# A change to a kernel

A Trainium2 kernel in Tile for eight cores. Each change is traced through the code before it is run; then its result is given, and at the end why.

## The inputs

From the reference program:

~~~python
kernel_name = 'mk_adj_preln_d4_adj_64_9318b7'
~~~

The reference program's inputs, by name, type and shape, before any split over the cores:

~~~text
x: bfloat16 [4096, 64]
adj: bfloat16 [4096, 4096]
L0_gnn_t: bfloat16 [1]
L1_gnn_W: bfloat16 [2, 128, 64]
L2_gnn_weight: bfloat16 [64, 64]
L2_gnn_bias: bfloat16 [64]
L3_gnn_t: bfloat16 [1]
L3_gnn_B: bfloat16 [64, 64]
L3_gnn_W1: bfloat16 [65, 256]
L3_gnn_b1: bfloat16 [256]
L3_gnn_W2: bfloat16 [256, 64]
L3_gnn_b2: bfloat16 [64]
~~~

## The kernel

This version passes the check below.

~~~python
import concourse.bass as bass
from concourse import mybir
BF = mybir.dt.bfloat16
F32 = mybir.dt.float32
I16 = mybir.dt.int16
ACT = mybir.ActivationFunctionType
OP = mybir.AluOpType
N = 4096
D = 64
P = 128
NT = 4
NB = 32
ROWS = 512
def input_shard_spec():
    return {
        "x": (("core_a", "core_b", "hbm"), None),
        "adj": (("core_a", "core_b", "hbm"), None),
    }
def kernel(tc, ins, outs):
    nc = tc.nc
    from contextlib import ExitStack
    with ExitStack() as st:
        big = st.enter_context(tc.sbuf_pool(name="big", bufs=1))
        sm = st.enter_context(tc.sbuf_pool(name="sm", bufs=1))
        ps_tp = st.enter_context(tc.psum_pool(name="ps_tp", bufs=2))
        ps_acc = st.enter_context(tc.psum_pool(name="ps_acc", bufs=1))
        ps_z = st.enter_context(tc.psum_pool(name="ps_z", bufs=1))
        ps_s = st.enter_context(tc.psum_pool(name="ps_s", bufs=3))
        def t_(shape, dt, name):
            return sm.tile(shape, dt, name=name)
        a_nat = [big.tile([P, NT, 512], BF, name=f"a_nat{c}") for c in range(8)]
        at = [big.tile([P, 4, ROWS], BF, name=f"at{c}") for c in range(8)]
        msk = [big.tile([P, 4, ROWS], BF, name=f"msk{c}") for c in range(8)]
        w = [big.tile([P, 4, ROWS], I16, name=f"w{c}") for c in range(8)]
        def atb(b):
            return at[b // 4][:, b % 4, :]
        xb = t_([P, NT, D], BF, "xb")
        nc.sync.dma_start(out=xb[:], in_=ins["x"].rearrange("(t p) d -> p t d", p=P))
        adj_r = ins["adj"].rearrange("(t p) j -> p t j", p=P)
        for c in range(8):
            nc.sync.dma_start(out=a_nat[c][:], in_=adj_r[:, :, c * 512 : (c + 1) * 512])
        W = ins["L1_gnn_W"]
        wa, wb = [], []
        for k in range(2):
            wa_k = t_([P, D], BF, f"wa{k}")
            wb_k = t_([P, 2, D], BF, f"wb{k}")
            nc.gpsimd.memset(wb_k[:], 0.0)
            for h in range(2):
                nc.scalar.dma_start(out=wa_k[h * D : (h + 1) * D, :], in_=W[k, 0:D, :])
                nc.scalar.dma_start(out=wb_k[h * D : (h + 1) * D, h, :], in_=W[k, D : 2 * D, :])
            wa.append(wa_k)
            wb.append(wb_k)
        w2s = t_([P, D], BF, "w2s")
        b2i = t_([D, 2, D], BF, "b2i")
        w1s = t_([P, 2, 256], BF, "w1s")
        nc.gpsimd.memset(w1s[:], 0.0)
        for h in range(2):
            nc.sync.dma_start(out=w2s[h * D : (h + 1) * D, :], in_=ins["L2_gnn_weight"][:, :])
            nc.sync.dma_start(out=b2i[:, h, :], in_=ins["L3_gnn_B"][:, :])
            nc.sync.dma_start(out=w1s[h * D : (h + 1) * D, h, :], in_=ins["L3_gnn_W1"][0:D, :])
        l2b = t_([P, D], BF, "l2b")
        nc.sync.dma_start(out=l2b[:], in_=ins["L2_gnn_bias"][:].partition_broadcast(P))
        l3b2 = t_([P, D], BF, "l3b2")
        nc.sync.dma_start(out=l3b2[:], in_=ins["L3_gnn_b2"][:].partition_broadcast(P))
        w2m = t_([P, 2, D], BF, "w2m")
        nc.sync.dma_start(out=w2m[:], in_=ins["L3_gnn_W2"].rearrange("(k p) d -> p k d", p=P))
        w1t = t_([P, 2], BF, "w1t")
        nc.sync.dma_start(out=w1t[:], in_=ins["L3_gnn_W1"][D, :].rearrange("(k p) -> p k", p=P))
        b1 = t_([P, 2], BF, "b1")
        nc.sync.dma_start(out=b1[:], in_=ins["L3_gnn_b1"].rearrange("(k p) -> p k", p=P))
        tt = t_([P, 1], BF, "tt")
        nc.sync.dma_start(out=tt[:], in_=ins["L3_gnn_t"][:].partition_broadcast(P))
        ident = t_([P, P], BF, "ident")
        nc.gpsimd.memset(ident[:], 0.0)
        nc.gpsimd.affine_select(out=ident[:], in_=ident[:], compare_op=OP.not_equal, fill=1.0, base=0,
                                pattern=[[-1, P]], channel_multiplier=1)
        eps = t_([P, 1], F32, "eps")
        nc.vector.memset(eps[:], 1e-5)
        tri = t_([P, P], BF, "tri")
        nc.gpsimd.memset(tri[:], -128.0)
        nc.gpsimd.affine_select(out=tri[:], in_=tri[:], compare_op=OP.is_gt, fill=0.0, base=0,
                                pattern=[[-1, P]], channel_multiplier=1)
        nc.gpsimd.affine_select(out=tri[:], in_=tri[:], compare_op=OP.not_equal, fill=12800.0, base=0,
                                pattern=[[-1, P]], channel_multiplier=1)
        csel = t_([P, 8, 32], BF, "csel")
        nc.gpsimd.memset(csel[:], 0.0)
        nc.gpsimd.affine_select(out=csel[:], in_=csel[:], compare_op=OP.not_equal, fill=1.0, base=0,
                                pattern=[[1, 8], [-1, 32]], channel_multiplier=0)
        later = t_([P, NB, P], BF, "later")
        nc.gpsimd.memset(later[:], -128.0)
        for q in range(4):
            sl = later[32 * q : 32 * q + 32, :, :]
            nc.gpsimd.affine_select(out=sl, in_=sl, compare_op=OP.is_gt, fill=0.0, base=q,
                                    pattern=[[-1, NB], [0, P]], channel_multiplier=4)
        ones32 = t_([P, 32], BF, "ones32")
        nc.vector.memset(ones32[:], 1.0)
        id2 = t_([P, D], BF, "id2")
        nc.vector.tensor_copy(id2[0:D, :], ident[0:D, 0:D])
        nc.vector.tensor_copy(id2[D:P, :], ident[D:P, D:P])
        nrs_sel = t_([P, 1], F32, "nrs_sel")
        nc.vector.memset(nrs_sel[:], -1.0 / 32.0)
        def ln_relu(xr, h, tag):
            stats = t_([P, NT, 6], F32, f"st_{tag}")
            mv = t_([P, NT, 2], F32, f"mv_{tag}")
            rel = t_([P, NT, D], F32, f"rel_{tag}")
            std = t_([P, NT], F32, f"std_{tag}")
            rstd = t_([P, NT], F32, f"rstd_{tag}")
            for t in range(NT):
                nc.vector.bn_stats(stats[:, t, :], xr[:, t, :])
            for t in range(NT):
                nc.vector.bn_aggr(mv[:, t, :], stats[:, t, :])
            nc.scalar.activation(std[:], mv[:, :, 1], ACT.Sqrt, bias=eps[:])
            for t in range(NT):
                nc.vector.tensor_scalar(rel[:, t, :], xr[:, t, :], mv[:, t, 0:1], 0.0, OP.subtract, OP.max)
            nc.vector.reciprocal(rstd[:], std[:])
            nc.vector.tensor_tensor(h[:], rel[:], rstd[:].unsqueeze(2).to_broadcast([P, NT, D]), OP.mult)
        def transpose_local(h, tag):
            pt = ps_z.tile([P, 2, P], BF, name="zt")
            for k in range(2):
                nc.tensor.transpose(pt[:, k, :], h[:, 2 * k : 2 * k + 2, :].rearrange("p t d -> p (t d)"), ident[:])
            hT = t_([P, 2, P], BF, f"hT_{tag}")
            nc.vector.tensor_copy(hT[:], pt[:])
            return hT
        def aggregate(hall, mov):
            acc = ps_acc.tile([P, ROWS], F32, name="acc")
            for b in range(NB):
                o = (b % 2) * D
                nc.tensor.matmul(acc[o : o + D, :], lhsT=hall[:, b // 4, (b % 4) * D : (b % 4 + 1) * D], rhs=mov(b),
                                 start=(b < 2), stop=(b >= NB - 2))
            return acc
        def evac_acc(acc, tag):
            a = t_([P, ROWS], BF, f"agg_{tag}")
            nc.vector.tensor_copy(a[:, 0:256], acc[:, 0:256])
            nc.scalar.copy(a[:, 256:512], acc[:, 256:512])
            return a
        xf = t_([P, NT, D], F32, "xf")
        nc.vector.tensor_copy(xf[:], xb[:])
        h0 = t_([P, NT, D], BF, "h0")
        ln_relu(xf, h0, "0")
        xr1 = t_([P, NT, D], F32, "xr1")
        nc.vector.scalar_tensor_tensor(xr1[:], h0[:], -0.1, xf[:], OP.mult, OP.add)
        h1 = t_([P, NT, D], BF, "h1")
        ln_relu(xr1, h1, "1")
        all1 = t_([P, 8, NT * D], BF, "all1")
        all0 = t_([P, 8, NT * D], BF, "all0")
        ally = t_([P, 8, NT * D], BF, "ally")
        all2 = t_([P, 8, NT * D], BF, "all2")
        all3 = t_([P, 8, NT * D], BF, "all3")
        allo = t_([P, 8, NT * D], BF, "allo")
        cc = st.enter_context(tc.collective(
            replica_groups=[list(range(8))],
            shared_outs=[all1[:], all0[:], ally[:], all2[:], all3[:], allo[:]], sems=6))
        def gather(k, dst, src):
            inc = cc.remote_dma_broadcast_einops(dst[:], src[:].rearrange("p t d -> p (t d)"), remote_sem=cc.sems[k],
                                                 repeat="R p f -> S p R f")
            cc.wait_inc(cc.sems[k], inc, acquire=[dst[:]])
        gather(1, all1, h1)
        gather(0, all0, h0)
        for c in range(8):
            for half in range(2):
                pt = ps_tp.tile([P, 2, ROWS], BF, name="pt")
                for u in range(2):
                    bl = half * 2 + u
                    for t in range(NT):
                        nc.tensor.transpose(pt[:, u, t * P : (t + 1) * P], a_nat[c][:, t, bl * P : (bl + 1) * P], ident[:])
                nc.vector.tensor_copy(at[c][:, half * 2 : half * 2 + 2, :], pt[:])
        h1T = transpose_local(h1, "1")
        def hop(k, hall, hT, tag):
            acc = aggregate(hall, atb)
            a = evac_acc(acc, tag)
            z = ps_z.tile([P, NT, D], F32, name="zt")
            for t in range(NT):
                nc.tensor.matmul(z[:, t, :], lhsT=hT[:, t // 2, :], rhs=wb[k][:, t % 2, :], start=True, stop=False)
                nc.tensor.matmul(z[:, t, :], lhsT=a[:, t * P : (t + 1) * P], rhs=wa[k][:], start=False, stop=True)
            return z
        z1 = hop(0, all1, h1T, "1")
        y1 = t_([P, NT, D], BF, "y1")
        nc.scalar.activation(y1[:], z1[:], ACT.Tanh)
        gather(2, ally, y1)
        y1T = transpose_local(y1, "y1")
        z2 = hop(1, ally, y1T, "2")
        y2 = t_([P, NT, D], F32, "y2")
        nc.scalar.activation(y2[:], z2[:], ACT.Tanh)
        xr2 = t_([P, NT, D], F32, "xr2")
        nc.vector.tensor_tensor(xr2[:], xr1[:], y2[:], OP.add)
        h2 = t_([P, NT, D], BF, "h2")
        ln_relu(xr2, h2, "2")
        gather(3, all2, h2)
        xr2b = t_([P, NT, D], F32, "xr2b")
        nc.vector.tensor_tensor(xr2b[:], xr2[:], l2b[:].unsqueeze(1).to_broadcast([P, NT, D]), OP.add)
        for c in range(8):
            nc.vector.tensor_scalar(msk[c][:], at[c][:], 0.0, None, OP.not_equal)
        cnt_ps = ps_s.tile([P, ROWS], F32, name="s")
        for b in range(NB):
            q, g = b % 4, b // 4
            nc.tensor.matmul(cnt_ps[32 * q : 32 * q + 32, :], lhsT=csel[:, g, :], rhs=msk[g][:, q, :],
                             start=(g == 0), stop=(g == 7))
        cnt = t_([P, ROWS], BF, "cnt")
        nc.vector.tensor_copy(cnt[:], cnt_ps[:])
        for b in range(NB):
            s = ps_s.tile([P, ROWS], F32, name="s")
            nc.tensor.matmul(s[:], lhsT=tri[:], rhs=msk[b // 4][:, b % 4, :], start=True, stop=False)
            nc.tensor.matmul(s[:], lhsT=later[:, b, :], rhs=cnt[:], start=False, stop=True)
            dst = w[b // 4][:, b % 4, :]
            if b % 2:
                nc.vector.tensor_scalar(dst, s[:], 0.0, None, OP.max)
            else:
                nc.scalar.activation(dst, s[:], ACT.Relu)
        acc = aggregate(all2, lambda b: w[b // 4][:, b % 4, :].bitcast(BF))
        a = evac_acc(acc, "w")
        z3 = ps_z.tile([P, NT, D], F32, name="zt")
        for t in range(NT):
            nc.tensor.matmul(z3[:, t, :], lhsT=a[:, t * P : (t + 1) * P], rhs=w2s[:], start=True, stop=True)
        xr3 = t_([P, NT, D], F32, "xr3")
        nc.vector.scalar_tensor_tensor(xr3[:], z3[:], float(2.0**27), xr2b[:], OP.mult, OP.add)
        h3 = t_([P, NT, D], BF, "h3")
        ln_relu(xr3, h3, "3")
        gather(4, all3, h3)
        acc0 = aggregate(all0, atb)
        a0 = evac_acc(acc0, "0")
        z0 = ps_z.tile([P, NT, D], F32, name="zt")
        for t in range(NT):
            nc.tensor.matmul(z0[:, t, :], lhsT=a0[:, t * P : (t + 1) * P], rhs=id2[:], start=True, stop=True)
        prod = t_([P, NT, D], F32, "prod")
        nc.vector.tensor_tensor(prod[:], z0[:], h0[:], OP.mult)
        outer = t_([P, NT], F32, "outer")
        nc.vector.tensor_reduce(outer[:], prod[:], axis=mybir.AxisListType.X, op=OP.add)
        rowc = t_([P, NT], F32, "rowc")
        nc.vector.tensor_scalar(rowc[:], outer[:], -0.01, 1.0, OP.mult, OP.add)
        rs_ps = ps_s.tile([P, ROWS], F32, name="s")
        for b in range(NB):
            q, g = b % 4, b // 4
            nc.tensor.matmul(rs_ps[32 * q : 32 * q + 32, :], lhsT=ones32[:], rhs=atb(b), start=(g == 0), stop=(g == 7))
        rs = t_([P, ROWS], F32, "rs")
        nc.vector.tensor_copy(rs[:], rs_ps[:])
        nrs_ps = ps_z.tile([P, NT], F32, name="zt")
        for t in range(NT):
            nc.tensor.matmul(nrs_ps[:, t : t + 1], lhsT=rs[:, t * P : (t + 1) * P], rhs=nrs_sel[:], start=True, stop=True)
        nrs = t_([P, NT], F32, "nrs")
        nc.vector.tensor_copy(nrs[:], nrs_ps[:])
        h3T = transpose_local(h3, "3")
        hs = t_([P, NT, D], BF, "hs")
        nc.vector.tensor_tensor(hs[:], h3[:], nrs[:].unsqueeze(2).to_broadcast([P, NT, D]), OP.mult)
        hsT = transpose_local(hs, "hs")
        bt_ps = ps_z.tile([P, D], BF, name="zt")
        nc.tensor.transpose(bt_ps[:], b2i[:].rearrange("p h d -> p (h d)"), ident[0:D, 0:D])
        bts = t_([P, D], BF, "bts")
        nc.vector.tensor_copy(bts[:], bt_ps[:])
        btz = t_([P, 2, D], BF, "btz")
        nc.vector.memset(btz[:], 0.0)
        for h in range(2):
            nc.vector.tensor_copy(btz[h * D : (h + 1) * D, h, :], bts[h * D : (h + 1) * D, :])
        b1f = t_([P, 2], F32, "b1f")
        nc.vector.tensor_tensor(b1f[:], w1t[:], tt[:].to_broadcast([P, 2]), OP.mult)
        nc.vector.tensor_tensor(b1f[:], b1f[:], b1[:], OP.add)
        hid = t_([P, 2, 2, 2, P], BF, "hid")
        for k in range(2):
            hp = ps_s.tile([P, 2, 2, P], F32, name="s")
            for par in range(2):
                nc.tensor.matmul(hp[:, par, :, :], lhsT=w1s[:, par, k * P : (k + 1) * P], rhs=h3T[:], start=True, stop=True)
            nc.scalar.activation(hid[:, k, :, :, :], hp[:], ACT.Tanh, bias=b1f[:, k : k + 1])
        xr4 = t_([P, NT, D], F32, "xr4")
        nc.vector.tensor_tensor(xr4[:], xr3[:], l3b2[:].unsqueeze(1).to_broadcast([P, NT, D]), OP.add)
        nc.vector.tensor_tensor(xr4[:], xr4[:], rowc[:].unsqueeze(2).to_broadcast([P, NT, D]), OP.add)
        acc3 = aggregate(all3, atb)
        a3 = evac_acc(acc3, "3")
        z4 = ps_z.tile([P, NT, D], F32, name="zt")
        for t in range(NT):
            for k in range(2):
                nc.tensor.matmul(z4[:, t, :], lhsT=hid[:, k, t % 2, t // 2, :], rhs=w2m[:, k, :], start=(k == 0), stop=False)
            nc.tensor.matmul(z4[:, t, :], lhsT=hsT[:, t // 2, :], rhs=btz[:, t % 2, :], start=False, stop=False)
            nc.tensor.matmul(z4[:, t, :], lhsT=a3[:, t * P : (t + 1) * P], rhs=bts[:], start=False, stop=True)
        fin = t_([P, NT, D], BF, "fin")
        nc.vector.tensor_tensor(fin[:], z4[:], xr4[:], OP.add)
        gather(5, allo, fin)
        nc.sync.dma_start(out=outs[0].rearrange("(r t p) d -> p (r t) d", p=P, t=NT),
                          in_=allo[:].rearrange("p r (t d) -> p (r t) d", t=NT))
~~~

## The check

Each version is built for the chip and then run in the instruction-level simulator with its race detector on. The run must end, and the outputs must be finite and agree with the reference within bounds. A version can fail by a data race, a semaphore race, a deadlock, NaN or inf, wrong values, a read of memory that it has not written, or a refusal by the build. The simulator fills memory that was never written with NaN and refuses most reads of bytes that still belong to an earlier tile. Tile gives a tile its slot at its first write; tiles of one tag take their slots in the order in which the code first writes them, while other ready work may be reordered; a deadlock over slots is found when the kernel is built.

## Change 1, to the kernel above

~~~diff
--- before.py
+++ after.py
@@ -5,6 +5,7 @@
 I16 = mybir.dt.int16
 ACT = mybir.ActivationFunctionType
 OP = mybir.AluOpType
+ENG = mybir.EngineType
 N = 4096
 D = 64
 P = 128
@@ -21,39 +22,153 @@
     from contextlib import ExitStack
     with ExitStack() as st:
         big = st.enter_context(tc.sbuf_pool(name="big", bufs=1))
+        nat = st.enter_context(tc.sbuf_pool(name="nat", bufs=3))
         sm = st.enter_context(tc.sbuf_pool(name="sm", bufs=1))
-        ps_tp = st.enter_context(tc.psum_pool(name="ps_tp", bufs=2))
         ps_acc = st.enter_context(tc.psum_pool(name="ps_acc", bufs=1))
         ps_z = st.enter_context(tc.psum_pool(name="ps_z", bufs=1))
-        ps_s = st.enter_context(tc.psum_pool(name="ps_s", bufs=3))
+        ps_s = st.enter_context(tc.psum_pool(name="ps_s", bufs=6))
         def t_(shape, dt, name):
             return sm.tile(shape, dt, name=name)
-        a_nat = [big.tile([P, NT, 512], BF, name=f"a_nat{c}") for c in range(8)]
         at = [big.tile([P, 4, ROWS], BF, name=f"at{c}") for c in range(8)]
         msk = [big.tile([P, 4, ROWS], BF, name=f"msk{c}") for c in range(8)]
         w = [big.tile([P, 4, ROWS], I16, name=f"w{c}") for c in range(8)]
         def atb(b):
             return at[b // 4][:, b % 4, :]
+        st.enter_context(tc.manual_schedule(engines={ENG.PE, ENG.Activation, ENG.DVE, ENG.Pool, ENG.SP}))
         xb = t_([P, NT, D], BF, "xb")
-        nc.sync.dma_start(out=xb[:], in_=ins["x"].rearrange("(t p) d -> p t d", p=P))
+        nc.scalar.dma_start(out=xb[:], in_=ins["x"].rearrange("(t p) d -> p t d", p=P))
+        nc.scalar.preload_act_table(ACT.Tanh)
         adj_r = ins["adj"].rearrange("(t p) j -> p t j", p=P)
-        for c in range(8):
+        a_nat = [None] * 8
+        def load_adj(c):
+            a_nat[c] = nat.tile([P, NT, 512], BF, name="a_nat")
             nc.sync.dma_start(out=a_nat[c][:], in_=adj_r[:, :, c * 512 : (c + 1) * 512])
+        ident = t_([P, P], BF, "ident")
+        nc.gpsimd.memset(ident[:], 0.0)
+        nc.gpsimd.affine_select(out=ident[:], in_=ident[:], compare_op=OP.not_equal, fill=1.0, base=0,
+                                pattern=[[-1, P]], channel_multiplier=1)
+        wab = t_([P, 2, D], BF, "wab")
+        wbb = t_([P, 2, 2, D], BF, "wbb")
+        nc.vector.memset(wbb[:], 0.0)
+        csel = t_([P, 8, 32], BF, "csel")
+        nc.gpsimd.memset(csel[:], 0.0)
+        nc.gpsimd.affine_select(out=csel[:], in_=csel[:], compare_op=OP.not_equal, fill=1.0, base=0,
+                                pattern=[[1, 8], [-1, 32]], channel_multiplier=0)
+        oneh = t_([P, 8, P], BF, "oneh")
+        w1s = t_([P, 2, 256], BF, "w1s")
+        ones32 = t_([P, 32], BF, "ones32")
+        nc.vector.memset(ones32[:], 1.0)
+        nrs_sel = t_([P, 1], F32, "nrs_sel")
+        nc.vector.memset(nrs_sel[:], -1.0 / 32.0)
+        for c in range(3):
+            load_adj(c)
+        def ln_relu(xr, h, tag):
+            stats = t_([P, NT, 6], F32, f"st_{tag}")
+            mv = t_([P, NT, 2], F32, f"mv_{tag}")
+            rel = t_([P, NT, D], F32, f"rel_{tag}")
+            rstd = t_([P, NT], F32, f"rstd_{tag}")
+            for t in range(NT):
+                nc.vector.bn_stats(stats[:, t, :], xr[:, t, :])
+            for t in range(NT):
+                nc.vector.bn_aggr(mv[:, t, :], stats[:, t, :])
+            nc.gpsimd.tensor_scalar(rstd[:], mv[:, :, 1], 1e-5, -0.5, OP.add, OP.pow)
+            for t in range(NT):
+                nc.vector.tensor_scalar(rel[:, t, :], xr[:, t, :], mv[:, t, 0:1], 0.0, OP.subtract, OP.max)
+            nc.vector.tensor_tensor(h[:], rel[:], rstd[:].unsqueeze(2).to_broadcast([P, NT, D]), OP.mult)
+        def transpose_local(h, tag):
+            pt = ps_z.tile([P, 2, P], BF, name="zt")
+            for k in range(2):
+                nc.tensor.transpose(pt[:, k, :], h[:, 2 * k : 2 * k + 2, :].rearrange("p t d -> p (t d)"), ident[:])
+            hT = t_([P, 2, P], BF, f"hT_{tag}")
+            nc.scalar.copy(hT[:], pt[:])
+            return hT
+        def agg_chunk(acc, c, hall, mov):
+            for b in range(4 * c, 4 * c + 4):
+                o = (b % 2) * D
+                nc.tensor.matmul(acc[o : o + D, :], lhsT=hall[:, b // 4, (b % 4) * D : (b % 4 + 1) * D], rhs=mov(b),
+                                 start=(b < 2), stop=(b >= NB - 2))
+        def aggregate(hall, mov):
+            acc = ps_acc.tile([P, ROWS], F32, name="acc")
+            for c in range(8):
+                agg_chunk(acc, c, hall, mov)
+            return acc
+        def evac_acc(acc, tag):
+            a = t_([P, ROWS], BF, f"agg_{tag}")
+            nc.vector.tensor_copy(a[:, 0:256], acc[:, 0:256])
+            nc.scalar.copy(a[:, 256:512], acc[:, 256:512])
+            return a
+        h0 = t_([P, NT, D], BF, "h0")
+        ln_relu(xb, h0, "0")
+        tri = t_([P, P], BF, "tri")
+        nc.gpsimd.memset(tri[:], -128.0)
+        nc.gpsimd.affine_select(out=tri[:], in_=tri[:], compare_op=OP.is_gt, fill=0.0, base=0,
+                                pattern=[[-1, P]], channel_multiplier=1)
+        nc.gpsimd.affine_select(out=tri[:], in_=tri[:], compare_op=OP.not_equal, fill=12800.0, base=0,
+                                pattern=[[-1, P]], channel_multiplier=1)
+        xr1 = t_([P, NT, D], F32, "xr1")
+        nc.vector.scalar_tensor_tensor(xr1[:], h0[:], -0.1, xb[:], OP.mult, OP.add)
+        h1 = t_([P, NT, D], BF, "h1")
+        ln_relu(xr1, h1, "1")
+        all1 = t_([P, 8, NT * D], BF, "all1")
+        all0 = t_([P, 8, NT * D], BF, "all0")
+        ally = t_([P, 8, NT * D], BF, "ally")
+        all2 = t_([P, 8, NT * D], BF, "all2")
+        all3 = t_([P, 8, NT * D], BF, "all3")
+        allo = t_([P, 8, NT * D], BF, "allo")
+        cc = st.enter_context(tc.collective(
+            replica_groups=[list(range(8))],
+            shared_outs=[all1[:], all0[:], ally[:], all2[:], all3[:], allo[:]], sems=6))
+        def gather(k, dst, src):
+            inc = cc.remote_dma_broadcast_einops(dst[:], src[:].rearrange("p t d -> p (t d)"), remote_sem=cc.sems[k],
+                                                 repeat="R p f -> S p R f")
+            cc.wait_inc(cc.sems[k], inc, acquire=[dst[:]])
+        gather(1, all1, h1)
+        suf = t_([P, 4, 32], BF, "suf")
+        nc.gpsimd.memset(suf[:], -128.0)
+        for q in range(4):
+            sl = suf[32 * q : 32 * q + 32, :, :]
+            nc.gpsimd.affine_select(out=sl, in_=sl, compare_op=OP.is_gt, fill=0.0, base=q,
+                                    pattern=[[-1, 4], [-4, 32]], channel_multiplier=4)
+        nc.gpsimd.memset(oneh[:], 0.0)
+        for q in range(4):
+            sl = oneh[32 * q : 32 * q + 32, :, :]
+            nc.gpsimd.affine_select(out=sl, in_=sl, compare_op=OP.not_equal, fill=1.0, base=0,
+                                    pattern=[[-1, 8], [0, P]], channel_multiplier=1)
+        nc.gpsimd.memset(w1s[:], 0.0)
+        dve_evac = {7, 8, 10, 12, 14, 15}
+        def tp(c):
+            for half in range(2):
+                pt = ps_s.tile([P, ROWS], F32, name="s")
+                ptb = pt[:].bitcast(BF).rearrange("p (u i) -> p u i", u=2)
+                for u in range(2):
+                    bl = half * 2 + u
+                    for t in range(NT):
+                        nc.tensor.transpose(ptb[:, u, t * P : (t + 1) * P], a_nat[c][:, t, bl * P : (bl + 1) * P], ident[:])
+                dst = at[c][:, half * 2 : half * 2 + 2, :]
+                if 2 * c + half in dve_evac:
+                    nc.vector.tensor_copy(dst, ptb)
+                else:
+                    nc.scalar.copy(dst, ptb)
+        def mask(c):
+            nc.vector.tensor_scalar(msk[c][:], at[c][:], 0.0, None, OP.not_equal)
+        cnt_ps = [None]
+        def count(c):
+            if c == 0:
+                cnt_ps[0] = ps_z.tile([P, ROWS], F32, name="zt")
+            for q in range(4):
+                nc.tensor.matmul(cnt_ps[0][32 * q : 32 * q + 32, :], lhsT=csel[:, c, :], rhs=msk[c][:, q, :],
+                                 start=(c == 0), stop=(c == 7))
+        for c in range(5):
+            tp(c)
+            mask(c)
+            if c + 3 < 8:
+                load_adj(c + 3)
         W = ins["L1_gnn_W"]
-        wa, wb = [], []
-        for k in range(2):
-            wa_k = t_([P, D], BF, f"wa{k}")
-            wb_k = t_([P, 2, D], BF, f"wb{k}")
-            nc.gpsimd.memset(wb_k[:], 0.0)
-            for h in range(2):
-                nc.scalar.dma_start(out=wa_k[h * D : (h + 1) * D, :], in_=W[k, 0:D, :])
-                nc.scalar.dma_start(out=wb_k[h * D : (h + 1) * D, h, :], in_=W[k, D : 2 * D, :])
-            wa.append(wa_k)
-            wb.append(wb_k)
+        for h in range(2):
+            nc.sync.dma_start(out=wab[h * D : (h + 1) * D, :, :], in_=W[:, 0:D, :].rearrange("k d e -> d k e"))
+            nc.sync.dma_start(out=wbb[h * D : (h + 1) * D, :, h, :], in_=W[:, D : 2 * D, :].rearrange("k d e -> d k e"))
         w2s = t_([P, D], BF, "w2s")
         b2i = t_([D, 2, D], BF, "b2i")
-        w1s = t_([P, 2, 256], BF, "w1s")
-        nc.gpsimd.memset(w1s[:], 0.0)
         for h in range(2):
             nc.sync.dma_start(out=w2s[h * D : (h + 1) * D, :], in_=ins["L2_gnn_weight"][:, :])
             nc.sync.dma_start(out=b2i[:, h, :], in_=ins["L3_gnn_B"][:, :])
@@ -70,142 +185,99 @@
         nc.sync.dma_start(out=b1[:], in_=ins["L3_gnn_b1"].rearrange("(k p) -> p k", p=P))
         tt = t_([P, 1], BF, "tt")
         nc.sync.dma_start(out=tt[:], in_=ins["L3_gnn_t"][:].partition_broadcast(P))
-        ident = t_([P, P], BF, "ident")
-        nc.gpsimd.memset(ident[:], 0.0)
-        nc.gpsimd.affine_select(out=ident[:], in_=ident[:], compare_op=OP.not_equal, fill=1.0, base=0,
-                                pattern=[[-1, P]], channel_multiplier=1)
-        eps = t_([P, 1], F32, "eps")
-        nc.vector.memset(eps[:], 1e-5)
-        tri = t_([P, P], BF, "tri")
-        nc.gpsimd.memset(tri[:], -128.0)
-        nc.gpsimd.affine_select(out=tri[:], in_=tri[:], compare_op=OP.is_gt, fill=0.0, base=0,
-                                pattern=[[-1, P]], channel_multiplier=1)
-        nc.gpsimd.affine_select(out=tri[:], in_=tri[:], compare_op=OP.not_equal, fill=12800.0, base=0,
-                                pattern=[[-1, P]], channel_multiplier=1)
-        csel = t_([P, 8, 32], BF, "csel")
-        nc.gpsimd.memset(csel[:], 0.0)
-        nc.gpsimd.affine_select(out=csel[:], in_=csel[:], compare_op=OP.not_equal, fill=1.0, base=0,
-                                pattern=[[1, 8], [-1, 32]], channel_multiplier=0)
-        later = t_([P, NB, P], BF, "later")
-        nc.gpsimd.memset(later[:], -128.0)
-        for q in range(4):
-            sl = later[32 * q : 32 * q + 32, :, :]
-            nc.gpsimd.affine_select(out=sl, in_=sl, compare_op=OP.is_gt, fill=0.0, base=q,
-                                    pattern=[[-1, NB], [0, P]], channel_multiplier=4)
-        ones32 = t_([P, 32], BF, "ones32")
-        nc.vector.memset(ones32[:], 1.0)
-        id2 = t_([P, D], BF, "id2")
-        nc.vector.tensor_copy(id2[0:D, :], ident[0:D, 0:D])
-        nc.vector.tensor_copy(id2[D:P, :], ident[D:P, D:P])
-        nrs_sel = t_([P, 1], F32, "nrs_sel")
-        nc.vector.memset(nrs_sel[:], -1.0 / 32.0)
-        def ln_relu(xr, h, tag):
-            stats = t_([P, NT, 6], F32, f"st_{tag}")
-            mv = t_([P, NT, 2], F32, f"mv_{tag}")
-            rel = t_([P, NT, D], F32, f"rel_{tag}")
-            std = t_([P, NT], F32, f"std_{tag}")
-            rstd = t_([P, NT], F32, f"rstd_{tag}")
-            for t in range(NT):
-                nc.vector.bn_stats(stats[:, t, :], xr[:, t, :])
-            for t in range(NT):
-                nc.vector.bn_aggr(mv[:, t, :], stats[:, t, :])
-            nc.scalar.activation(std[:], mv[:, :, 1], ACT.Sqrt, bias=eps[:])
-            for t in range(NT):
-                nc.vector.tensor_scalar(rel[:, t, :], xr[:, t, :], mv[:, t, 0:1], 0.0, OP.subtract, OP.max)
-            nc.vector.reciprocal(rstd[:], std[:])
-            nc.vector.tensor_tensor(h[:], rel[:], rstd[:].unsqueeze(2).to_broadcast([P, NT, D]), OP.mult)
-        def transpose_local(h, tag):
-            pt = ps_z.tile([P, 2, P], BF, name="zt")
-            for k in range(2):
-                nc.tensor.transpose(pt[:, k, :], h[:, 2 * k : 2 * k + 2, :].rearrange("p t d -> p (t d)"), ident[:])
-            hT = t_([P, 2, P], BF, f"hT_{tag}")
-            nc.vector.tensor_copy(hT[:], pt[:])
-            return hT
-        def aggregate(hall, mov):
-            acc = ps_acc.tile([P, ROWS], F32, name="acc")
-            for b in range(NB):
-                o = (b % 2) * D
-                nc.tensor.matmul(acc[o : o + D, :], lhsT=hall[:, b // 4, (b % 4) * D : (b % 4 + 1) * D], rhs=mov(b),
-                                 start=(b < 2), stop=(b >= NB - 2))
-            return acc
-        def evac_acc(acc, tag):
-            a = t_([P, ROWS], BF, f"agg_{tag}")
-            nc.vector.tensor_copy(a[:, 0:256], acc[:, 0:256])
-            nc.scalar.copy(a[:, 256:512], acc[:, 256:512])
-            return a
-        xf = t_([P, NT, D], F32, "xf")
-        nc.vector.tensor_copy(xf[:], xb[:])
-        h0 = t_([P, NT, D], BF, "h0")
-        ln_relu(xf, h0, "0")
-        xr1 = t_([P, NT, D], F32, "xr1")
-        nc.vector.scalar_tensor_tensor(xr1[:], h0[:], -0.1, xf[:], OP.mult, OP.add)
-        h1 = t_([P, NT, D], BF, "h1")
-        ln_relu(xr1, h1, "1")
-        all1 = t_([P, 8, NT * D], BF, "all1")
-        all0 = t_([P, 8, NT * D], BF, "all0")
-        ally = t_([P, 8, NT * D], BF, "ally")
-        all2 = t_([P, 8, NT * D], BF, "all2")
-        all3 = t_([P, 8, NT * D], BF, "all3")
-        allo = t_([P, 8, NT * D], BF, "allo")
-        cc = st.enter_context(tc.collective(
-            replica_groups=[list(range(8))],
-            shared_outs=[all1[:], all0[:], ally[:], all2[:], all3[:], allo[:]], sems=6))
-        def gather(k, dst, src):
-            inc = cc.remote_dma_broadcast_einops(dst[:], src[:].rearrange("p t d -> p (t d)"), remote_sem=cc.sems[k],
-                                                 repeat="R p f -> S p R f")
-            cc.wait_inc(cc.sems[k], inc, acquire=[dst[:]])
-        gather(1, all1, h1)
-        gather(0, all0, h0)
-        for c in range(8):
-            for half in range(2):
-                pt = ps_tp.tile([P, 2, ROWS], BF, name="pt")
-                for u in range(2):
-                    bl = half * 2 + u
-                    for t in range(NT):
-                        nc.tensor.transpose(pt[:, u, t * P : (t + 1) * P], a_nat[c][:, t, bl * P : (bl + 1) * P], ident[:])
-                nc.vector.tensor_copy(at[c][:, half * 2 : half * 2 + 2, :], pt[:])
         h1T = transpose_local(h1, "1")
-        def hop(k, hall, hT, tag):
-            acc = aggregate(hall, atb)
-            a = evac_acc(acc, tag)
+        for c in range(4):
+            count(c)
+        tp(5)
+        mask(5)
+        acc1 = ps_acc.tile([P, ROWS], F32, name="acc")
+        for c in range(3):
+            agg_chunk(acc1, c, all1, atb)
+        tp(6)
+        mask(6)
+        agg_chunk(acc1, 3, all1, atb)
+        agg_chunk(acc1, 4, all1, atb)
+        tp(7)
+        mask(7)
+        agg_chunk(acc1, 5, all1, atb)
+        agg_chunk(acc1, 6, all1, atb)
+        for c in range(4, 8):
+            count(c)
+        agg_chunk(acc1, 7, all1, atb)
+        a1 = evac_acc(acc1, "1")
+        cnt = t_([P, ROWS], BF, "cnt")
+        nc.vector.tensor_copy(cnt[:], cnt_ps[0][:])
+        ecl = t_([P, ROWS], BF, "ecl")
+        def suffix():
+            e_ps = ps_s.tile([P, ROWS], F32, name="s")
+            nc.tensor.matmul(e_ps[:], lhsT=suf[:].rearrange("p q g -> p (q g)"), rhs=cnt[:], start=True, stop=True)
+            nc.vector.tensor_scalar(ecl[:], e_ps[:], -16384.0, None, OP.max)
+        s_ps = {}
+        def w_tri(b):
+            s_ps[b] = ps_s.tile([P, ROWS], F32, name="s")
+            nc.tensor.matmul(s_ps[b][:], lhsT=tri[:], rhs=msk[b // 4][:, b % 4, :], start=True, stop=False)
+        def w_carry(g):
+            for q in range(4):
+                nc.tensor.matmul(s_ps[4 * g + q][:], lhsT=oneh[32 * q : 32 * q + 32, g, :], rhs=ecl[32 * q : 32 * q + 32, :],
+                                 start=False, stop=True)
+        def w_evac(b, eng):
+            dst = w[b // 4][:, b % 4, :]
+            if eng == "v":
+                nc.vector.tensor_scalar(dst, s_ps[b][:], 0.0, None, OP.max)
+            else:
+                nc.scalar.activation(dst, s_ps[b][:], ACT.Relu)
+        def w_round(g, engs="avav"):
+            for q in range(4):
+                w_tri(4 * g + q)
+            w_carry(g)
+            for q in range(4):
+                w_evac(4 * g + q, engs[q])
+        def z_local(k, hT):
             z = ps_z.tile([P, NT, D], F32, name="zt")
             for t in range(NT):
-                nc.tensor.matmul(z[:, t, :], lhsT=hT[:, t // 2, :], rhs=wb[k][:, t % 2, :], start=True, stop=False)
-                nc.tensor.matmul(z[:, t, :], lhsT=a[:, t * P : (t + 1) * P], rhs=wa[k][:], start=False, stop=True)
+                nc.tensor.matmul(z[:, t, :], lhsT=hT[:, t // 2, :], rhs=wbb[:, k, t % 2, :], start=(t == 0), stop=False,
+                                 skip_group_check=True)
             return z
-        z1 = hop(0, all1, h1T, "1")
+        def z_agg(k, z, a):
+            for t in range(NT):
+                nc.tensor.matmul(z[:, t, :], lhsT=a[:, t * P : (t + 1) * P], rhs=wab[:, k, :], start=False, stop=(t == 3),
+                                 skip_group_check=True)
+        z1 = z_local(0, h1T)
+        z_agg(0, z1, a1)
         y1 = t_([P, NT, D], BF, "y1")
         nc.scalar.activation(y1[:], z1[:], ACT.Tanh)
         gather(2, ally, y1)
+        gather(0, all0, h0)
+        suffix()
+        w_round(0)
+        w_round(1)
         y1T = transpose_local(y1, "y1")
-        z2 = hop(1, ally, y1T, "2")
+        w_round(2)
+        acc = aggregate(ally, atb)
+        a2 = evac_acc(acc, "2")
+        z2 = z_local(1, y1T)
+        z_agg(1, z2, a2)
         y2 = t_([P, NT, D], F32, "y2")
         nc.scalar.activation(y2[:], z2[:], ACT.Tanh)
+        for q in range(4):
+            w_tri(12 + q)
+        w_carry(3)
+        for q in range(4):
+            w_evac(12 + q, "a")
         xr2 = t_([P, NT, D], F32, "xr2")
         nc.vector.tensor_tensor(xr2[:], xr1[:], y2[:], OP.add)
         h2 = t_([P, NT, D], BF, "h2")
         ln_relu(xr2, h2, "2")
         gather(3, all2, h2)
+        w_round(4)
+        w_round(5)
+        w_round(6)
+        w_round(7)
         xr2b = t_([P, NT, D], F32, "xr2b")
         nc.vector.tensor_tensor(xr2b[:], xr2[:], l2b[:].unsqueeze(1).to_broadcast([P, NT, D]), OP.add)
-        for c in range(8):
-            nc.vector.tensor_scalar(msk[c][:], at[c][:], 0.0, None, OP.not_equal)
-        cnt_ps = ps_s.tile([P, ROWS], F32, name="s")
-        for b in range(NB):
-            q, g = b % 4, b // 4
-            nc.tensor.matmul(cnt_ps[32 * q : 32 * q + 32, :], lhsT=csel[:, g, :], rhs=msk[g][:, q, :],
-                             start=(g == 0), stop=(g == 7))
-        cnt = t_([P, ROWS], BF, "cnt")
-        nc.vector.tensor_copy(cnt[:], cnt_ps[:])
-        for b in range(NB):
-            s = ps_s.tile([P, ROWS], F32, name="s")
-            nc.tensor.matmul(s[:], lhsT=tri[:], rhs=msk[b // 4][:, b % 4, :], start=True, stop=False)
-            nc.tensor.matmul(s[:], lhsT=later[:, b, :], rhs=cnt[:], start=False, stop=True)
-            dst = w[b // 4][:, b % 4, :]
-            if b % 2:
-                nc.vector.tensor_scalar(dst, s[:], 0.0, None, OP.max)
-            else:
-                nc.scalar.activation(dst, s[:], ACT.Relu)
+        id2 = t_([P, D], BF, "id2")
+        nc.vector.tensor_copy(id2[0:D, :], ident[0:D, 0:D])
+        nc.vector.tensor_copy(id2[D:P, :], ident[D:P, D:P])
         acc = aggregate(all2, lambda b: w[b // 4][:, b % 4, :].bitcast(BF))
         a = evac_acc(acc, "w")
         z3 = ps_z.tile([P, NT, D], F32, name="zt")
@@ -217,31 +289,32 @@
         ln_relu(xr3, h3, "3")
         gather(4, all3, h3)
         acc0 = aggregate(all0, atb)
-        a0 = evac_acc(acc0, "0")
+        rs_ps = ps_s.tile([P, ROWS], F32, name="s")
+        for b in range(NB):
+            q, g = b % 4, b // 4
+            nc.tensor.matmul(rs_ps[32 * q : 32 * q + 32, :], lhsT=ones32[:], rhs=atb(b), start=(g == 0), stop=(g == 7))
+        a0 = t_([P, ROWS], BF, "agg_0")
+        nc.scalar.copy(a0[:], acc0[:])
+        rs = t_([P, ROWS], F32, "rs")
+        nc.scalar.copy(rs[:], rs_ps[:])
+        nrs_ps = ps_z.tile([P, NT], F32, name="zt")
+        for t in range(NT):
+            nc.tensor.matmul(nrs_ps[:, t : t + 1], lhsT=rs[:, t * P : (t + 1) * P], rhs=nrs_sel[:], start=True, stop=True)
+        nrs = t_([P, NT], F32, "nrs")
+        nc.vector.tensor_copy(nrs[:], nrs_ps[:])
         z0 = ps_z.tile([P, NT, D], F32, name="zt")
         for t in range(NT):
             nc.tensor.matmul(z0[:, t, :], lhsT=a0[:, t * P : (t + 1) * P], rhs=id2[:], start=True, stop=True)
         prod = t_([P, NT, D], F32, "prod")
         nc.vector.tensor_tensor(prod[:], z0[:], h0[:], OP.mult)
+        h3T = transpose_local(h3, "3")
+        hs = t_([P, NT, D], BF, "hs")
+        nc.vector.tensor_tensor(hs[:], h3[:], nrs[:].unsqueeze(2).to_broadcast([P, NT, D]), OP.mult)
+        hsT = transpose_local(hs, "hs")
         outer = t_([P, NT], F32, "outer")
         nc.vector.tensor_reduce(outer[:], prod[:], axis=mybir.AxisListType.X, op=OP.add)
         rowc = t_([P, NT], F32, "rowc")
         nc.vector.tensor_scalar(rowc[:], outer[:], -0.01, 1.0, OP.mult, OP.add)
-        rs_ps = ps_s.tile([P, ROWS], F32, name="s")
-        for b in range(NB):
-            q, g = b % 4, b // 4
-            nc.tensor.matmul(rs_ps[32 * q : 32 * q + 32, :], lhsT=ones32[:], rhs=atb(b), start=(g == 0), stop=(g == 7))
-        rs = t_([P, ROWS], F32, "rs")
-        nc.vector.tensor_copy(rs[:], rs_ps[:])
-        nrs_ps = ps_z.tile([P, NT], F32, name="zt")
-        for t in range(NT):
-            nc.tensor.matmul(nrs_ps[:, t : t + 1], lhsT=rs[:, t * P : (t + 1) * P], rhs=nrs_sel[:], start=True, stop=True)
-        nrs = t_([P, NT], F32, "nrs")
-        nc.vector.tensor_copy(nrs[:], nrs_ps[:])
-        h3T = transpose_local(h3, "3")
-        hs = t_([P, NT, D], BF, "hs")
-        nc.vector.tensor_tensor(hs[:], h3[:], nrs[:].unsqueeze(2).to_broadcast([P, NT, D]), OP.mult)
-        hsT = transpose_local(hs, "hs")
         bt_ps = ps_z.tile([P, D], BF, name="zt")
         nc.tensor.transpose(bt_ps[:], b2i[:].rearrange("p h d -> p (h d)"), ident[0:D, 0:D])
         bts = t_([P, D], BF, "bts")
@@ -255,21 +328,26 @@
         nc.vector.tensor_tensor(b1f[:], b1f[:], b1[:], OP.add)
         hid = t_([P, 2, 2, 2, P], BF, "hid")
         for k in range(2):
-            hp = ps_s.tile([P, 2, 2, P], F32, name="s")
+            hp = ps_s.tile([P, ROWS], F32, name="s")
+            hv = hp[:].rearrange("p (a b c) -> p a b c", a=2, b=2)
             for par in range(2):
-                nc.tensor.matmul(hp[:, par, :, :], lhsT=w1s[:, par, k * P : (k + 1) * P], rhs=h3T[:], start=True, stop=True)
-            nc.scalar.activation(hid[:, k, :, :, :], hp[:], ACT.Tanh, bias=b1f[:, k : k + 1])
+                nc.tensor.matmul(hv[:, par, :, :], lhsT=w1s[:, par, k * P : (k + 1) * P], rhs=h3T[:], start=True, stop=True)
+            nc.scalar.activation(hid[:, k, :, :, :], hv, ACT.Tanh, bias=b1f[:, k : k + 1])
         xr4 = t_([P, NT, D], F32, "xr4")
         nc.vector.tensor_tensor(xr4[:], xr3[:], l3b2[:].unsqueeze(1).to_broadcast([P, NT, D]), OP.add)
         nc.vector.tensor_tensor(xr4[:], xr4[:], rowc[:].unsqueeze(2).to_broadcast([P, NT, D]), OP.add)
+        z4 = ps_z.tile([P, NT, D], F32, name="zt")
+        for t in range(NT):
+            for k in range(2):
+                nc.tensor.matmul(z4[:, t, :], lhsT=hid[:, k, t % 2, t // 2, :], rhs=w2m[:, k, :], start=(k == 0 and t == 0),
+                                 stop=False, skip_group_check=True)
+            nc.tensor.matmul(z4[:, t, :], lhsT=hsT[:, t // 2, :], rhs=btz[:, t % 2, :], start=False, stop=False,
+                             skip_group_check=True)
         acc3 = aggregate(all3, atb)
         a3 = evac_acc(acc3, "3")
-        z4 = ps_z.tile([P, NT, D], F32, name="zt")
-        for t in range(NT):
-            for k in range(2):
-                nc.tensor.matmul(z4[:, t, :], lhsT=hid[:, k, t % 2, t // 2, :], rhs=w2m[:, k, :], start=(k == 0), stop=False)
-            nc.tensor.matmul(z4[:, t, :], lhsT=hsT[:, t // 2, :], rhs=btz[:, t % 2, :], start=False, stop=False)
-            nc.tensor.matmul(z4[:, t, :], lhsT=a3[:, t * P : (t + 1) * P], rhs=bts[:], start=False, stop=True)
+        for t in range(NT):
+            nc.tensor.matmul(z4[:, t, :], lhsT=a3[:, t * P : (t + 1) * P], rhs=bts[:], start=False, stop=(t == 3),
+                             skip_group_check=True)
         fin = t_([P, NT, D], BF, "fin")
         nc.vector.tensor_tensor(fin[:], z4[:], xr4[:], OP.add)
         gather(5, allo, fin)
~~~

### Trace

1. The hunks in order.
- Head: adds `ENG`, a `nat` pool (`bufs=3`) and `manual_schedule` on five engines; drops `ps_tp`; `ps_s` goes from 3 to 6.
- Setup: `xb` load moves to the scalar queue, `a_nat` becomes a rotating tag, and `wab`/`wbb` replace `wa`/`wb`. `oneh` and `suf` replace `later`.
- `ln_relu`: Sqrt and reciprocal become a gpsimd add/pow; input is `xb` directly.
- Transposes use bitcast `"s"` tiles, evacuated by ACT or DVE; masks and counts are interleaved, and `cnt_ps` moves to `"zt"`.
- Hop 1 is split by chunk; `z_local`/`z_agg` use one `start` per bank.
- The `w` blocks become rounds with `suffix`, `w_tri`, `w_carry`, `w_evac`.
- `gather(0)` moves later; the tail is reordered; `z4` starts before `acc3`.

2. PSUM banks. `ps_acc` 1, `ps_z` 1 and `ps_s` 6 make 8 of 8. Each `"s"` tile is 512 fp32, 2 KiB; its bitcast gives 1024 bf16, viewed as u=2 by 512. Each transpose writes 128 contiguous even-aligned elements, so every pair is an aligned word. In SBUF, eight 4 KiB `a_nat` tiles become three and the 8 KiB `later` becomes 2 KiB plus 256 bytes, so use falls.

3. `a_nat` rotation. `load_adj(0..2)` fill three slots. After `tp(0)`, `load_adj(3)` takes the slot that `tp(0)` read; after `tp(4)`, `load_adj(7)` follows `tp(4)`'s reads. Does `tp(5)` have its data? `load_adj(5)` was issued in trip c=2, 6 in c=3 and 7 in c=4. The adjacency loads on the sync queue wait on PE, and PE's earlier transposes need only earlier loads, `ident` and the evacuations of earlier `"s"` tiles. No cycle.

4. Fixed engine order at the start. Pool: `ident`, `csel`, `rstd_0`, `tri`, `rstd_1`, `gather(1)`, `suf`, `oneh`, `w1s`. DVE does the statistics for `rstd_0`, then multiplies after Pool. `rel` needs only `mv`, so DVE has no wait backwards on Pool. If the wait of `gather(1)` holds Pool, the items behind it are `suf`, `oneh` and `w1s`; nothing that produces `h1` needs them. The `w1s` DMA sits on sync after all eight adjacency loads, so its wait cannot hold back `tp`. ACT evacuates halves 0 to 6, 9, 11, 13; DVE takes 7, 8, 10, 12, 14, 15. `mask(c)` follows both halves of chunk c in code order. No engine waits on something behind itself.

5. `"zt"` with one slot. First writes: `h1T` transposes, `cnt_ps`, `z1`, `y1T`, `z2`, `z3`, `nrs_ps`, `z0`, `h3T`, `hsT`, `bt_ps`, `z4`. The risk is `cnt_ps`, open from `count(0)` to `count(7)` while other PE work runs. Between them come `tp(5..7)` on `"s"` and `agg_chunk` on `"acc"`; no `"zt"` write intervenes. `nc.vector.tensor_copy(cnt[:], cnt_ps[0][:])` precedes `z_local(0, h1T)` in code, and DVE's copy depends on counts already queued on PE ahead of `z1`. That copy sits behind `evac_acc(acc1, "1")`, whose matmuls are also ahead. Later, `nrs` is copied before `z0`, `prod` is computed before `h3T`, and `hs` needs `nrs` and `h3` only. The slot chain is acyclic.

6. Written bits in `z_local`. `start=(t == 0)` clears the bank on all four quadrants, since M is 128. At t=1 columns 64..127 have clear bits, so the first matmul overwrites; t=3 likewise. `z_agg` then adds with bits set. The Trainium skill's PSUM page gives exactly this idiom for groups sharing a bank with disjoint columns. For `z4`, only `k == 0 and t == 0` starts; t=0,k=1 adds, t=1,k=0 overwrites, and `a3` adds last. The sums are right.

7. Counts. `csel[:, c, :]` has 1 in column c, so row 32q+c of `cnt_ps` is the count of block 4c+q and rows g=8..31 get zeros. `start=(c == 0)` comes once per quadrant, and different quadrants are independent. All 128 rows are written, so `cnt` has no unwritten rows. Counts at most 128 are exact in bf16.

8. `suf`. On partition 32q+g the select value is q + 4g − q' − 4g' = b − b'. It keeps −128 where b > b', else 0. Column 32q'+g' therefore sums −128 times counts of later blocks; rows g ≥ 8 carry count zero. Middle case b'=13 (q'=1, g'=3) takes b=14..31. Last case b'=31 gives 0. This agrees with the removed `later`.

9. Does the clamp at −16384 change results? `tri` contributes at most 12800, so a clamped carry leaves a value no higher than −3584, and Relu gives 0 just as the unclamped sum does. Unclamped carries are −128·n with n ≤ 128, exact in bf16 `ecl`. Closed.

10. `oneh` and the carry. In quadrant q, value p' − g is zero at p'=g, so `oneh[32q+g, g, :]` is 1. Matmul K=32 broadcasts `ecl[32q+g]` to all 128 rows of `s_ps[4g+q]`. Start partitions 0, 32, 64, 96 are legal row tiles. The PSUM warning about different row tiles writing one bank needs a test: carry q=0..3 go to four separate `"s"` tiles, hence four banks. The earlier `tri` write into each bank uses all 128 rows, overlapping the row strip the carry uses, so the two are not disjoint row tiles running side by side. Each bank's `tri` starts it and its carry stops it.

11. `"s"` slots in the rounds. A round holds four tiles before its first evacuation; six slots suffice even with two still held by earlier tiles. `w_round(1)` needs two slots from round 0's evacuations, which need `w_carry(0)`, already issued. ACT reaches those after `y1`, itself dependent on `z1`, issued earlier on PE. `w_round(2)` stands after `y1T`; ACT copies `y1T` after round 1's evacuations. No cycle.

12. Gathers. `gather(2)` and then `gather(0)` use distinct sems, one use each. `h0` is never overwritten; `all0` is first read at `acc0`, after the wait. All cores run the same order, so Pool blocked on one gather does not withhold a source another core needs. `rstd_2` depends on `ally` anyway, and `rstd_3` on `all2`.

13. Operand and data checks. Pool add/pow reads and writes SBUF: variance + 1e-5 is positive, so no NaN. The Trainium skill does not say whether Pool implements pow; this stays a residual risk. `wbb` is fully memset before its partial DMAs, and `wbb[:, k, t % 2, :]` equals the former `wb[k][:, t % 2, :]`. `wab` receives both halves. `id2` is written before `z0`. ACT copies from PSUM to SBUF are legal. `evac_acc` has DVE and ACT reading one bank; Tile's bank tracking orders such a pair, and explicit engine order does not by itself remove that dependency.

14. The riskiest access is the row-tiled carry accumulating into the open `s_ps` groups; it closes on `s_ps[4 * g + q][:]`, one bank per row tile. Next is `cnt_ps` on the single `"zt"` slot, closed by its copy before `z_local`. No fault was traced. What remains is builder acceptance of the Pool pow and of the explicit schedule with collectives. The forecast is a pass.

Verdict before the run: it passes the check (chance of passing: 83 in 100).

### Result

The version was refused by the build.

~~~text
AssertionError: tensor_scalar on nc.gpsimd: op0=add and op1=pow must each be one of bypass, add, subtract, mult, max, min, is_equal, is_gt, is_ge, is_le, is_lt, the Pool engine's TENSOR_SCALAR op set (neuron-cc: NCC_IXCG966 "Instruction engine check failed (Pool)"; a bit-vector op pair is a Vector-engine-only form there, NCC_IBIR766). not_equal and the bit-vector ops run on nc.vector.tensor_scalar; divide, pow, mod and abs_max on neither engine's tensor_scalar
~~~

## Trying a fix

The message refuses a `tensor_scalar` on `nc.gpsimd` with `op0=add` and `op1=pow`: `add` is in Pool's listed set, `pow` is not, and `pow` is on neither engine's `tensor_scalar`. The only such line is `nc.gpsimd.tensor_scalar(rstd[:], mv[:, :, 1], 1e-5, -0.5, OP.add, OP.pow)` in `ln_relu`, which the change put in place of Sqrt and reciprocal. All four calls, tags 0 to 3, share it; step 13 left it as a residual risk. Moving the line to `nc.vector` would fail too. A repair must supply 1/sqrt(variance + 1e-5) from accepted instructions. The kernel's former ACT Sqrt with the `eps` bias, followed by the Vector reciprocal, does so with known accuracy. No other Pool `tensor_scalar` is printed, and the masks' `not_equal` runs on `nc.vector`.

~~~diff
--- before.py
+++ after.py
@@ -61,4 +61,6 @@
         nrs_sel = t_([P, 1], F32, "nrs_sel")
         nc.vector.memset(nrs_sel[:], -1.0 / 32.0)
+        eps = t_([P, 1], F32, "eps")
+        nc.vector.memset(eps[:], 1e-5)
         for c in range(3):
             load_adj(c)
@@ -67,4 +69,5 @@
             mv = t_([P, NT, 2], F32, f"mv_{tag}")
             rel = t_([P, NT, D], F32, f"rel_{tag}")
+            std = t_([P, NT], F32, f"std_{tag}")
             rstd = t_([P, NT], F32, f"rstd_{tag}")
             for t in range(NT):
@@ -72,7 +75,8 @@
             for t in range(NT):
                 nc.vector.bn_aggr(mv[:, t, :], stats[:, t, :])
-            nc.gpsimd.tensor_scalar(rstd[:], mv[:, :, 1], 1e-5, -0.5, OP.add, OP.pow)
+            nc.scalar.activation(std[:], mv[:, :, 1], ACT.Sqrt, bias=eps[:])
             for t in range(NT):
                 nc.vector.tensor_scalar(rel[:, t, :], xr[:, t, :], mv[:, t, 0:1], 0.0, OP.subtract, OP.max)
+            nc.vector.reciprocal(rstd[:], std[:])
             nc.vector.tensor_tensor(h[:], rel[:], rstd[:].unsqueeze(2).to_broadcast([P, NT, D]), OP.mult)
         def transpose_local(h, tag):
~~~

Sqrt and reciprocal are the forms that the passing kernel used, so the refused op pair is gone. In the fixed order DVE now waits on ACT in each `ln_relu`. For tag 2, ACT first drains the four evacuations of blocks 12 to 15, which need only PE work already issued, so no cycle forms. The small `eps` and `std` tiles fit. What remains is a second fault hidden by the refusal, perhaps in the row-tiled carry, the table preload or the manual schedule. Chance of passing: 80 in 100.

The patched version passed the check.

The run confirms the diagnosis and the whole patch, though not on a chip, and it tests no hunk alone. The patch cures the fault for the check, since the refused op pair is gone. It gives up the move of `rstd` off ACT: DVE's reciprocal now waits for an ACT Sqrt in each `ln_relu`, among the Tanh calls. The epsilon could also be added on `nc.vector` before a Sqrt without bias.

## Why change 1 failed

The rule is the build's own: each op of a Pool `tensor_scalar` must belong to that instruction's op set, and one op outside it is enough for a refusal. It is asserted while the instruction is built, at the first call, `ln_relu(xb, h0, "0")`, before any question of schedule, slot or value. The kernel before the change was protected because it asked Pool for no arithmetic of this kind.

On a chip. The build refuses this version, so no program exists and nothing reaches a chip.

The trace in hindsight. Step 13 met the instruction and left it open: "this stays a residual risk". Step 14 named builder acceptance again, and the verdict still gave 83 in 100 for a pass. That forecast is what failed. The code gave a warning: every `nc.gpsimd` call in the kernel before the change is a memset or an `affine_select`, and `OP.pow` appears nowhere in it. That marked an unproven form, though the exact op list stands only in the message.

Step 12's "Pool blocked on one gather" and step 4's "If the wait of `gather(1)` holds Pool" rest on a false picture. By default `cc.wait_inc` executes nothing and holds no engine; this core's later accesses to the acquired buffer wait. That slip does not touch the cause. The patched version passed, so the check found no second fault behind the refusal.

To carry over. When a change writes arithmetic as a `tensor_scalar`, check each of its ops against the op set that its engine has for that very instruction; an op that the passing kernel never used there is an open build risk.
